# A change to a kernel

A Trainium2 kernel in Tile. Each change is traced through the code before it is run; then its result is given, and at the end why.

## The inputs

From the reference program:

~~~python
kernel_name = 'mk_adj_ffn_d1_adj_256_4eeb09'
def setup_inputs(seed: int = 0):
    np.random.seed(seed)
    _w = jnp.asarray
    def _rec_inputs():
        import jax
        import jax.numpy as jnp
        _gk = jax.random.key(seed)
        x = -0.001003 + 1 * jax.random.normal(jax.random.fold_in(_gk, 1), (3327, 256), jnp.float32)
        _w = (1.0 + jnp.arange(3327, dtype=jnp.float32)) ** -0.5
        _w = _w / _w.mean()
        _pij = jnp.clip(0.00240457 * _w[:, None] * _w[None, :], 0.0, 1.0)
        _a = jax.random.uniform(jax.random.fold_in(_gk, 2), (3327, 3327)) < _pij
        _a = jnp.logical_or(_a, jnp.eye(3327, dtype=bool))
        _af = _a.astype(jnp.float32)
        adj = _af
        return x, adj
    x, adj = _rec_inputs()
    def _L0_gnn_setup():
        import jax, jax.numpy as jnp
        import numpy as np
        N = 6144
        H = 4
        D = 64
        IN_F = 256
        OUT_F = 256
        ALPHA = 0.2
        LN_EPS = 1e-05
        ADJ_P = 0.005
        key = jax.random.key(seed)
        k1, k2, k3, k4 = jax.random.split(key, 4)
        x = jax.random.normal(k1, (N, IN_F), dtype=jnp.float32)
        u = jax.random.uniform(k2, (N, N))
        adj = (u < ADJ_P).astype(jnp.float32)
        adj = jnp.maximum(adj, jnp.eye(N, dtype=jnp.float32))
        lim_W = 1.414 * np.sqrt(6.0 / (IN_F + OUT_F))
        W = jax.random.uniform(k3, (IN_F, OUT_F), minval=-lim_W, maxval=lim_W, dtype=jnp.float32)
        lim_a = 1.414 * np.sqrt(6.0 / (2 * D + 1))
        a = jax.random.uniform(k4, (2 * D, 1), minval=-lim_a, maxval=lim_a, dtype=jnp.float32)
        gamma = jnp.ones((OUT_F,), dtype=jnp.float32)
        beta = jnp.zeros((OUT_F,), dtype=jnp.float32)
        return {'x': x, 'adj': adj, 'W': W, 'a': a, 'gamma': gamma, 'beta': beta}
    _L0_gnn_all = _L0_gnn_setup()
    _L0_gnn_in = {k: v for k, v in _L0_gnn_all.items() if k in ('W', 'a', 'gamma', 'beta', )}
    del _L0_gnn_all
    def _L0_ffn_setup():
        import jax, jax.numpy as jnp
        import numpy as np
        D_MODEL = 256
        N_EXPERTS = 16
        HIDDEN = 512
        SCALE = 0.02
        key = jax.random.key(seed)
        ks = jax.random.split(key, 5)
        x = jax.random.normal(ks[0], (4, 8192, D_MODEL), dtype=jnp.float32)
        gate_w = jax.random.normal(ks[1], (D_MODEL, N_EXPERTS), dtype=jnp.float32) * SCALE
        gate_b = jnp.zeros((N_EXPERTS,), dtype=jnp.float32)
        w1 = jax.random.normal(ks[2], (N_EXPERTS, D_MODEL, HIDDEN), dtype=jnp.float32) * SCALE
        w2 = jax.random.normal(ks[3], (N_EXPERTS, D_MODEL, HIDDEN), dtype=jnp.float32) * SCALE
        w3 = jax.random.normal(ks[4], (N_EXPERTS, HIDDEN, D_MODEL), dtype=jnp.float32) * SCALE
        return {'x': x, 'gate_w': gate_w, 'gate_b': gate_b, 'w1': w1, 'w2': w2, 'w3': w3}
    _L0_ffn_all = _L0_ffn_setup()
    _L0_ffn_in = {k: v for k, v in _L0_ffn_all.items() if k in ('gate_w', 'gate_b', 'w1', 'w2', 'w3', )}
    del _L0_ffn_all
    return {
        "x": x,
        "adj": adj,
        "L0_gnn_W": _L0_gnn_in["W"],
        "L0_gnn_a": _L0_gnn_in["a"],
        "L0_gnn_gamma": _L0_gnn_in["gamma"],
        "L0_gnn_beta": _L0_gnn_in["beta"],
        "L0_ffn_gate_w": _L0_ffn_in["gate_w"],
        "L0_ffn_gate_b": _L0_ffn_in["gate_b"],
        "L0_ffn_w1": _L0_ffn_in["w1"],
        "L0_ffn_w2": _L0_ffn_in["w2"],
        "L0_ffn_w3": _L0_ffn_in["w3"],
    }
~~~

## The kernel

This version passes the check below.

~~~python
from contextlib import ExitStack
import concourse.bass as bass
import concourse.tile as tile
from concourse import mybir
from concourse._compat import with_exitstack
from concourse.masks import make_identity
F32 = mybir.dt.float32
FR = mybir.dt.float32r
BF = mybir.dt.bfloat16
AF = mybir.ActivationFunctionType
ALU = mybir.AluOpType
AX = mybir.AxisListType
P = 128
N = 3327
NT = 26
NP = NT * P
D = 256
H = 4
DH = 64
NE = 16
HID = 512
KC = D // P
JC = HID // P
GT = 4
GROUPS = [list(range(t, min(t + GT, NT))) for t in range(0, NT, GT)]
NG = len(GROUPS)
ALPHA = 0.2
EPS = 1e-5
NEG = -9000000000000000.0
CAP = 512
CT = CAP // P
PIECES = -(-NP // CAP)
LIST = PIECES * CAP
ROW = D + 4
NONE = float(1 << 20)
I32 = mybir.dt.int32
U32 = mybir.dt.uint32
@with_exitstack
def gnn_moe(ctx: ExitStack, tc: tile.TileContext, x, adj_t, W, a, gamma, beta, gate_w, gate_b, w1, w2, w3, out):
    nc = tc.nc
    const = ctx.enter_context(tc.tile_pool(name="const", bufs=1))
    wpool = ctx.enter_context(tc.tile_pool(name="wpool", bufs=2))
    def row_broadcast(ap, size, name):
        t = const.tile([P, size], F32, name=name)
        nc.scalar.dma_start(t, bass.AP(tensor=ap.tensor, offset=ap.offset, ap=[[0, P], [1, size]]))
        return t
    X = []
    def load_x(g):
        tiles = GROUPS[g]
        xg = const.tile([P, len(tiles), D], F32, name=f"x{g}")
        r0 = tiles[0] * P
        nc.sync.dma_start(xg, x[r0:r0 + len(tiles) * P, :].rearrange("(t p) d -> p t d", p=P))
        X.append(xg)
    load_x(0)
    a_bc = row_broadcast(a, 2 * DH, "a_bc")
    w_sb = const.tile([P, KC, D + H], F32, name="w_sb")
    nc.scalar.dma_start(w_sb[:, :, :D], W.rearrange("(k p) d -> p k d", p=P))
    load_x(1)
    beta_bc = row_broadcast(beta, D, "beta_bc")
    gamma_bc = row_broadcast(gamma, D, "gamma_bc")
    gb_bc = row_broadcast(gate_b, NE, "gb_bc")
    gw_sb = const.tile([P, KC, NE], F32, name="gw_sb")
    nc.scalar.dma_start(gw_sb, gate_w.rearrange("(k p) e -> p k e", p=P))
    ident = const.tile([P, P], F32, name="ident")
    make_identity(nc, ident)
    ones = const.tile([P, P], BF, name="ones")
    nc.vector.memset(ones, 1.0)
    neg_half = const.tile([P, GT], F32, name="neg_half")
    nc.vector.memset(neg_half, -0.5)
    number = const.tile([P, NE], F32, name="number")
    nc.gpsimd.iota(number, pattern=[[1, NE]], base=0, channel_multiplier=0, allow_small_or_imprecise_dtypes=True)
    before = const.tile([P, P], BF, name="before")
    nc.gpsimd.affine_select(before, ones, pattern=[[1, P]], base=0, channel_multiplier=-1,
                            compare_op=ALU.is_gt, fill=0.0)
    token = const.tile([P, NT], I32, name="token")
    nc.gpsimd.iota(token, pattern=[[P, NT]], base=0, channel_multiplier=1)
    base = const.tile([P, NE], F32, name="base")
    nc.gpsimd.iota(base, pattern=[[LIST, NE]], base=0, channel_multiplier=0, allow_small_or_imprecise_dtypes=True)
    column = const.tile([P, P], F32, name="column")
    nc.gpsimd.iota(column, pattern=[[1, P]], base=0, channel_multiplier=0, allow_small_or_imprecise_dtypes=True)
    piece = const.tile([P, NE, CT], F32, name="piece")
    nc.gpsimd.iota(piece, pattern=[[LIST // P, NE], [1, CT]], base=0, channel_multiplier=0,
                   allow_small_or_imprecise_dtypes=True)
    code = const.tile([P, NT], F32, name="code")
    nc.gpsimd.iota(code, pattern=[[P, NT]], base=1, channel_multiplier=1, allow_small_or_imprecise_dtypes=True)
    listed = const.tile([P, NE, CT], F32, name="listed")
    nc.vector.memset(listed, 0.0)
    index = const.tile([P, NE, CT], I32, name="index")
    where = const.tile([P, NT, 2], I32, name="where")
    tot = const.tile([P, NE], BF, name="tot")
    nc.vector.memset(tot, 0.0)
    chunks = const.tile([P, NE], I32, name="chunks")
    more = const.tile([P, 1], I32, name="more")
    a_sum = const.tile([P, DH], F32, name="a_sum")
    nc.vector.tensor_add(a_sum, a_bc[:, :DH], a_bc[:, DH:])
    normed = tc.dram_tile([NP, ROW], F32, name="normed")
    WE = {}
    def load_expert(e):
        t1 = wpool.tile([P, KC, HID], F32, name="w1e")
        t2 = wpool.tile([P, KC, HID], F32, name="w2e")
        t3 = wpool.tile([P, JC, D], F32, name="w3e")
        nc.sync.dma_start(t1, w1[e].rearrange("(k p) h -> p k h", p=P))
        nc.sync.dma_start(t2, w2[e].rearrange("(k p) h -> p k h", p=P))
        nc.sync.dma_start(t3, w3[e].rearrange("(j p) o -> p j o", p=P))
        WE[e] = (t1, t2, t3)
    with ExitStack() as gnn:
        hpool = gnn.enter_context(tc.tile_pool(name="hpool", bufs=1))
        stage = gnn.enter_context(tc.tile_pool(name="stage", bufs=3))
        masks = gnn.enter_context(tc.tile_pool(name="masks", bufs=3))
        work = gnn.enter_context(tc.tile_pool(name="work", bufs=2))
        tiny = gnn.enter_context(tc.tile_pool(name="tiny", bufs=2))
        ps_agg = gnn.enter_context(tc.tile_pool(name="ps_agg", bufs=4, space=bass.MemoryType.PSUM))
        ps_tr = gnn.enter_context(tc.tile_pool(name="ps_tr", bufs=2, space=bass.MemoryType.PSUM))
        ps_mm = gnn.enter_context(tc.tile_pool(name="ps_mm", bufs=2, space=bass.MemoryType.PSUM))
        def moments(src, T, name):
            mv = tiny.tile([P, GT, 2], F32, name=f"mv_{name}")
            for t in range(T):
                st = tiny.tile([P, 6], F32, name="st", bufs=4)
                nc.vector.bn_stats(st, src[t])
                nc.vector.bn_aggr(mv[:, t, :], st)
            rs = tiny.tile([P, 2, GT], F32, name=f"rs_{name}")
            nc.vector.tensor_scalar(rs[:, 0, :T], mv[:, :T, 1], EPS, None, op0=ALU.add)
            nc.gpsimd.tensor_tensor(rs[:, 0, :T], rs[:, 0, :T], neg_half[:, :T], op=ALU.pow)
            nc.vector.scalar_tensor_tensor(rs[:, 1, :T], mv[:, :T, 0], -1.0, rs[:, 0, :T], op0=ALU.mult, op1=ALU.mult)
            return rs
        def normalize(dst, src, rs, t):
            nc.scalar.activation(dst, src, AF.Identity, bias=rs[:, 1, t:t + 1], scale=rs[:, 0, t:t + 1])
        def transposed(src):
            pt = ps_tr.tile([P, KC, P], F32, name="pt")
            for k in range(KC):
                nc.tensor.transpose(pt[:, k, :], src[:, k * P:(k + 1) * P], ident)
            return pt
        for k in range(KC):
            ha = work.tile([P, H, DH], F32, name="ha", bufs=1)
            nc.vector.tensor_tensor(ha, w_sb[:, k, :D].rearrange("p (h d) -> p h d", h=H),
                                    a_sum[:, None, :].to_broadcast([P, H, DH]), op=ALU.mult)
            nc.vector.tensor_reduce(w_sb[:, k, D:], ha, AX.X, ALU.add)
        HI, LO = [], []
        er = hpool.tile([P, NT, H], F32, name="er")
        total = hpool.tile([P, KC, NT], F32, name="total")
        def h_stage(g):
            tiles = GROUPS[g]
            T = len(tiles)
            hi = hpool.tile([P, T, D + 2], FR, name=f"hi{g}")
            lo = hpool.tile([P, T, D], FR, name=f"lo{g}")
            nc.gpsimd.memset(hi[:, :, D:].bitcast(F32), 1.0)
            rs = moments([X[g][:, t, :] for t in range(T)], T, "x")
            for t in range(T):
                n = tiles[t]
                xn = work.tile([P, D], F32, name="xn")
                normalize(xn, X[g][:, t, :], rs, t)
                pt = transposed(xn)
                xnt = work.tile([P, KC, P], F32, name="xnt")
                for k in range(KC):
                    nc.scalar.activation(xnt[:, k, :], pt[:, k, :], AF.Identity, accum_out=total[:, k, n:n + 1])
                ph = ps_mm.tile([P, D + H], F32, name="ph")
                for k in range(KC):
                    nc.tensor.matmul(ph, xnt[:, k, :], w_sb[:, k, :], start=(k == 0), stop=(k == KC - 1))
                nc.scalar.copy(hi[:, t, :D], ph[:, :D])
                nc.vector.tensor_tensor(lo[:, t, :], ph[:, :D], hi[:, t, :D].bitcast(F32), op=ALU.subtract)
                nc.vector.tensor_copy(er[:, n, :], ph[:, D:])
            nc.gpsimd.tensor_tensor(X[g], X[g], beta_bc[:, None, :].to_broadcast([P, T, D]), op=ALU.add)
            HI.append(hi)
            LO.append(lo)
        on_off = hpool.tile([P, 2, NT, H], F32, name="on_off")
        csum = hpool.tile([P, D], F32, name="csum")
        def row_terms():
            nc.vector.scalar_tensor_tensor(er, er, ALPHA, er, op0=ALU.mult, op1=ALU.max)
            top = tiny.tile([P, NT, H], F32, name="top", bufs=1)
            nc.vector.tensor_scalar(top, er, NEG, None, op0=ALU.max)
            nc.vector.tensor_tensor(on_off[:, 0], er, top, op=ALU.subtract)
            nc.vector.tensor_scalar(on_off[:, 1], top, -1.0, NEG, op0=ALU.mult, op1=ALU.add)
            nc.vector.tensor_scalar(on_off, on_off, -150.0, None, op0=ALU.max)
            nc.scalar.activation(on_off, on_off, AF.Exp)
            sums = tiny.tile([P, KC], F32, name="sums", bufs=1)
            nc.vector.tensor_reduce(sums, total, AX.X, ALU.add)
            wide = work.tile([P, KC, P], F32, name="xnt")
            nc.vector.tensor_copy(wide, sums[:, :, None].to_broadcast([P, KC, P]))
            pc = ps_mm.tile([P, D + H], F32, name="ph")
            for k in range(KC):
                nc.tensor.matmul(pc[:, :D], wide[:, k, :], w_sb[:, k, :D], start=(k == 0), stop=(k == KC - 1))
            nc.scalar.copy(csum, pc[:, :D])
        def finish(g, agg):
            tiles = GROUPS[g]
            T = len(tiles)
            def heads(ap):
                return ap[:, :, None].to_broadcast([P, T, H])
            deg = heads(agg[:, :T, D])
            c = tiny.tile([P, 2, T, H], F32, name=f"c{T}")
            den = tiny.tile([P, 2, T, H], F32, name=f"den{T}")
            for i, kind in enumerate((float(N), 0.0)):
                nc.vector.scalar_tensor_tensor(c[:, i], deg, kind, on_off[:, i, tiles[0]:tiles[0] + T, :],
                                               op0=ALU.is_equal, op1=ALU.max)
            nc.vector.tensor_tensor(den[:, 0], c[:, 0], deg, op=ALU.mult)
            nc.vector.scalar_tensor_tensor(den[:, 1], deg, float(N), c[:, 1], op0=ALU.subtract, op1=ALU.mult)
            nc.vector.tensor_sub(den[:, 0], den[:, 0], den[:, 1])
            nc.vector.reciprocal(den[:, 1], den[:, 0])
            nc.vector.tensor_sub(c[:, 0], c[:, 0], c[:, 1])
            nc.vector.tensor_mul(c, c, den[:, 1:2].to_broadcast([P, 2, T, H]))
            hp = work.tile([P, GT, D], F32, name="hp")
            for t in range(T):
                for h in range(H):
                    nc.scalar.mul(hp[:, t, h * DH:(h + 1) * DH], csum[:, h * DH:(h + 1) * DH], c[:, 1, t, h:h + 1])
            yield
            wide = [P, T * H, DH]
            hv = hp[:, :T, :].rearrange("p t (h d) -> p (t h) d", h=H)
            av = agg[:, :T, :D]
            for t in range(T):
                at = agg[:, t, :D].rearrange("p (h d) -> p h d", h=H)
                nc.vector.tensor_tensor(at, at, c[:, 0, t, :, None].to_broadcast([P, H, DH]), op=ALU.mult)
            nc.vector.tensor_add(hp[:, :T, :], hp[:, :T, :], av)
            rs = moments([hp[:, t, :] for t in range(T)], T, "hp")
            yield
            for t in range(T):
                normalize(hp[:, t, :], hp[:, t, :], rs, t)
            nc.vector.tensor_tensor(hp[:, :T, :], hp[:, :T, :], gamma_bc[:, None, :].to_broadcast([P, T, D]), op=ALU.mult)
            nc.vector.tensor_add(X[g], X[g], hp[:, :T, :])
            r0 = tiles[0] * P
            nc.sync.dma_start(out[r0:r0 + T * P, :].rearrange("(t p) d -> p t d", p=P), X[g])
            yield
            rs = moments([X[g][:, t, :] for t in range(T)], T, "x1")
            yield
            pay = work.tile([P, GT, ROW], F32, name="pay")
            xt = work.tile([P, GT, KC, P], F32, name="xt", bufs=1)
            for t in range(T):
                normalize(pay[:, t, :D], X[g][:, t, :], rs, t)
            yield
            for t in range(T):
                pt = transposed(pay[:, t, :D])
                nc.scalar.copy(xt[:, t], pt)
            yield
            pl = ps_mm.tile([P, D + H], F32, name="ph")
            for t in range(T):
                for k in range(KC):
                    nc.tensor.matmul(pl[:, t * NE:(t + 1) * NE], xt[:, t, k, :], gw_sb[:, k, :],
                                     start=(k == 0), stop=(k == KC - 1))
            lg = tiny.tile([P, T, NE], F32, name=f"lg{T}")
            nc.vector.tensor_tensor(lg, pl[:, :T * NE].rearrange("p (t e) -> p t e", e=NE),
                                    gb_bc[:, None, :].to_broadcast([P, T, NE]), op=ALU.add)
            best = tiny.tile([P, T, 8], F32, name=f"best{T}")
            who = tiny.tile([P, T, 8], U32, name=f"who{T}")
            for t in range(T):
                nc.vector.max(best[:, t, :], lg[:, t, :])
                nc.vector.max_index(who[:, t, :], best[:, t, :], lg[:, t, :])
            names = pay[:, :T, D + 2:D + 4]
            nc.vector.tensor_copy(names, who[:, :, :2])
            hot = tiny.tile([P, T, 2, NE], F32, name=f"hot{T}")
            both = tiny.tile([P, T, NE], BF, name=f"both{T}")
            nc.vector.tensor_tensor(hot, number[:, None, None, :].to_broadcast([P, T, 2, NE]),
                                    names[:, :, :, None].to_broadcast([P, T, 2, NE]), op=ALU.is_equal)
            nc.vector.tensor_add(both, hot[:, :, 0, :], hot[:, :, 1, :])
            yield
            pl = ps_mm.tile([P, D + H], F32, name="ph")
            bv = both.rearrange("p t e -> p (t e)")
            nc.tensor.matmul(pl[:, :T * NE], before, bv, start=True, stop=False)
            for s in range(1, T):
                nc.tensor.matmul(pl[:, s * NE:T * NE], ones, bv[:, :(T - s) * NE], start=False, stop=False)
            nc.tensor.matmul(pl[:, :T * NE], ones, tot[:, None, :].to_broadcast([P, T, NE]), start=False, stop=True)
            more_tot = tiny.tile([P, NE], F32, name="more_tot")
            nc.vector.tensor_reduce(more_tot, both.rearrange("p t e -> p e t"), AX.X, ALU.add)
            nc.vector.tensor_add(tot, tot, more_tot)
            gap = tiny.tile([P, 2, T], F32, name=f"gap{T}")
            nc.vector.tensor_sub(gap[:, 0], best[:, :, 1], best[:, :, 0])
            nc.scalar.activation(gap[:, 0], gap[:, 0], AF.Exp)
            nc.vector.tensor_scalar(gap[:, 1], gap[:, 0], 1.0, None, op0=ALU.add)
            nc.vector.reciprocal(pay[:, :T, D], gap[:, 1])
            nc.vector.tensor_mul(pay[:, :T, D + 1], pay[:, :T, D], gap[:, 0])
            nc.sync.dma_start(normed[r0:r0 + T * P, :].rearrange("(t p) d -> p t d", p=P), pay[:, :T, :])
            at = tiny.tile([P, T, NE], F32, name=f"at{T}")
            to = tiny.tile([P, T, 2], F32, name=f"to{T}")
            split = tiny.tile([P, 2, T, 2], I32, name=f"split{T}")
            cr = tiny.tile([P, 2, T, 2], F32, name=f"cr{T}")
            nc.vector.tensor_tensor(at, pl[:, :T * NE].rearrange("p (t e) -> p t e", e=NE),
                                    base[:, None, :].to_broadcast([P, T, NE]), op=ALU.add)
            nc.vector.tensor_tensor(hot, hot, at[:, :, None, :].to_broadcast([P, T, 2, NE]), op=ALU.mult)
            nc.vector.tensor_reduce(to, hot, AX.X, ALU.add)
            toi = where[:, tiles[0]:tiles[0] + T, :]
            nc.vector.tensor_copy(toi, to)
            nc.vector.tensor_single_scalar(split[:, 0], toi, P - 1, op=ALU.bitwise_and)
            nc.vector.tensor_single_scalar(split[:, 1], toi, 7, op=ALU.logical_shift_right)
            nc.vector.tensor_copy(cr, split)
            hc = work.tile([P, 2 * GT, P], FR, name="hc", bufs=1)
            hr = work.tile([P, 2 * GT, NE * CT], FR, name="hr", bufs=1)
            for i in range(2 * T):
                t, k = divmod(i, 2)
                nc.vector.tensor_scalar(hc[:, i, :], column, cr[:, 0, t, k:k + 1], None, op0=ALU.is_equal)
                nc.vector.tensor_scalar(hr[:, i, :], piece.rearrange("p e t -> p (e t)"), cr[:, 1, t, k:k + 1],
                                        code[:, tiles[t]:tiles[t] + 1], op0=ALU.is_equal, op1=ALU.mult)
            yield
            pl = ps_mm.tile([P, D + H], F32, name="ph")
            for i in range(2 * T):
                nc.tensor.matmul(pl[:, :NE * CT], hc[:, i, :], hr[:, i, :], start=(i == 0), stop=(i == 2 * T - 1))
            nc.vector.tensor_add(listed, listed, pl[:, :NE * CT].rearrange("p (e t) -> p e t", t=CT))
        STEPS = [(g, mg) for g in range(NG) for mg in range(NG)]
        MK = {}
        def mask(step):
            g, mg = STEPS[step]
            T, c0, ms = len(GROUPS[g]), GROUPS[g][0] * P, GROUPS[mg]
            M = len(ms)
            sg = stage.tile([P, GT, GT * P], F32, name="sg")
            mk = masks.tile([P, GT, GT * P], FR, name="mk")
            nc.sync.dma_start(
                sg[:, :M, :T * P],
                adj_t[ms[0] * P:(ms[0] + M) * P, c0:c0 + T * P].rearrange("(m p) c -> p m c", p=P))
            nc.vector.tensor_scalar(mk[:, :M, :T * P], sg[:, :M, :T * P], 0.0, None, op0=ALU.is_gt)
            MK[step] = mk
        DUE = [0, 6, 28, 46, 58, 100, 112, 138, 168]
        now = 0
        pending = []
        def proceed(until):
            while pending and pending[0][0] <= until:
                _, g, i, pieces = pending.pop(0)
                next(pieces, None)
        def begin_finish(g, agg):
            pieces = finish(g, agg)
            pending.extend((now + due, g, i, pieces) for i, due in enumerate(DUE))
            pending.sort(key=lambda p: p[:3])
        h_stage(0)
        mask(0)
        for step, (g, mg) in enumerate(STEPS):
            T, M = len(GROUPS[g]), len(GROUPS[mg])
            if g == 0 and mg + 1 < NG:
                if mg + 2 < NG:
                    load_x(mg + 2)
                h_stage(mg + 1)
            if step + 1 < len(STEPS):
                mask(step + 1)
            if mg == 0:
                pa = [ps_agg.tile([P, D + 2], F32, name="pa") for _ in range(T)]
                agg = work.tile([P, GT, D + 1], F32, name="agg")
            mk = MK.pop(step)
            order = [(m, t) for t in range(T) for m in range(M)] if mg in (0, NG - 1) else \
                [(m, t) for m in range(M) for t in range(T)]
            for m, t in order:
                proceed(now)
                first, last = mg == 0 and m == 0, mg == NG - 1 and m == M - 1
                lhs = mk[:, m, t * P:(t + 1) * P]
                nc.tensor.matmul(pa[t], lhs, HI[mg][:, m, :], start=first, stop=False)
                nc.tensor.matmul(pa[t][:, :D], lhs, LO[mg][:, m, :], start=False, stop=last)
                now += 1
                if last:
                    nc.scalar.copy(agg[:, t, :], pa[t][:, :D + 1])
            if mg == NG - 1:
                if g == 0:
                    row_terms()
                begin_finish(g, agg)
                if g in (2, 3):
                    load_expert(g - 2)
        proceed(now + max(DUE))
        empty = tiny.tile([P, NE, CT], F32, name="empty", bufs=1)
        nc.vector.tensor_scalar(empty, listed, 0.0, NONE, op0=ALU.is_equal, op1=ALU.mult)
        nc.vector.scalar_tensor_tensor(index, listed, -1.0, empty, op0=ALU.add, op1=ALU.add)
        pl = ps_mm.tile([P, D + H], F32, name="ph")
        nc.tensor.matmul(pl[:, :NE], ones, tot, start=True, stop=True)
        count = tiny.tile([P, NE], F32, name="count", bufs=1)
        nc.vector.tensor_copy(count, pl[:, :NE])
        full = tiny.tile([P, NE, PIECES], F32, name="full", bufs=1)
        edge = tiny.tile([P, PIECES], F32, name="edge", bufs=1)
        nch = tiny.tile([P, NE], F32, name="nch", bufs=1)
        mxc = tiny.tile([P, 1], F32, name="mxc", bufs=1)
        nc.gpsimd.iota(edge, pattern=[[CAP, PIECES]], base=0, channel_multiplier=0,
                       allow_small_or_imprecise_dtypes=True)
        nc.vector.tensor_tensor(full, count[:, :, None].to_broadcast([P, NE, PIECES]),
                                edge[:, None, :].to_broadcast([P, NE, PIECES]), op=ALU.is_gt)
        nc.vector.tensor_reduce(nch, full, AX.X, ALU.add)
        nc.vector.tensor_scalar(nch, nch, 1.0, None, op0=ALU.max)
        nc.vector.tensor_copy(chunks, nch)
        nc.vector.tensor_reduce(mxc, nch, AX.X, ALU.max)
        nc.vector.tensor_copy(more, mxc)
    with ExitStack() as ffn:
        keep = ffn.enter_context(tc.tile_pool(name="keep", bufs=1))
        XE = [keep.tile([P, CT, ROW], F32, name=f"xe{i}") for i in range(3)]
        for xe in XE:
            nc.gpsimd.memset(xe, 0.0)
        inp = ffn.enter_context(tc.tile_pool(name="inp", bufs=2))
        small = ffn.enter_context(tc.tile_pool(name="small", bufs=3))
        hidden = ffn.enter_context(tc.tile_pool(name="hidden", bufs=2))
        gates = ffn.enter_context(tc.tile_pool(name="gates", bufs=3))
        ps_h = ffn.enter_context(tc.tile_pool(name="ps_h", bufs=2, space=bass.MemoryType.PSUM))
        ps_y = ffn.enter_context(tc.tile_pool(name="ps_y", bufs=2, space=bass.MemoryType.PSUM))
        ps_t = ffn.enter_context(tc.tile_pool(name="ps_t", bufs=2, space=bass.MemoryType.PSUM))
        def at_rows(idx, t):
            return bass.IndirectOffsetOnAxis(ap=idx[:, t:t + 1], axis=0)
        def fetch(xe, idx, name):
            for t in range(CT):
                nc.gpsimd.indirect_dma_start(out=xe[:, t, :], out_offset=None, in_=normed, in_offset=at_rows(idx, t),
                                             bounds_check=NP - 1, oob_is_err=False)
            hit = small.tile([P, CT, 2], F32, name="hit")
            weight = small.tile([P, CT], F32, name="weight")
            nc.vector.scalar_tensor_tensor(hit, xe[:, :, D + 2:], name, xe[:, :, D:D + 2],
                                           op0=ALU.is_equal, op1=ALU.mult)
            nc.vector.tensor_reduce(weight, hit, AX.X, ALU.add)
            return xe, idx, weight
        def turned(xe):
            xt = inp.tile([P, KC, CAP], F32, name="xte")
            for k in range(KC):
                pt = ps_t.tile([P, CAP], F32, name="pt")
                for t in range(CT):
                    nc.tensor.transpose(pt[:, t * P:(t + 1) * P], xe[:, t, k * P:(k + 1) * P], ident)
                nc.scalar.copy(xt[:, k, :], pt)
            return xt
        def up(w, xt):
            t1, t2, _ = w
            hid = hidden.tile([P, JC, CAP], F32, name="hid")
            for j in range(JC):
                p1 = ps_h.tile([P, CAP], F32, name="p1")
                p2 = ps_h.tile([P, CAP], F32, name="p2")
                for p, wt in ((p1, t1), (p2, t2)):
                    for k in range(KC):
                        nc.tensor.matmul(p, wt[:, k, j * P:(j + 1) * P], xt[:, k, :],
                                         start=(k == 0), stop=(k == KC - 1))
                s = gates.tile([P, CAP], F32, name="s")
                nc.scalar.activation(s, p1, AF.Silu)
                nc.vector.tensor_mul(hid[:, j, :], s, p2)
            return hid
        def down(w, hid, idx, weight):
            done = []
            for t in range(CT):
                py = ps_y.tile([P, D], F32, name="py")
                for j in range(JC):
                    nc.tensor.matmul(py, hid[:, j, t * P:(t + 1) * P], w[2][:, j, :],
                                     start=(j == 0), stop=(j == JC - 1))
                y = gates.tile([P, D], F32, name="y", bufs=6)
                nc.vector.tensor_scalar(y, py, weight[:, t:t + 1], None, op0=ALU.mult)
                i = nc.gpsimd.indirect_dma_start(out=out, out_offset=at_rows(idx, t), in_=y, in_offset=None,
                                                 bounds_check=NP - 1, oob_is_err=False, compute_op=ALU.add)
                for earlier in done:
                    tc.declare_no_dep(i.ins, earlier.ins, reason="rows of different tokens")
                done.append(i)
        def begin(e):
            return fetch(XE[e % 3], index[:, e, :], float(e))
        ready = {e: begin(e) for e in range(2)}
        xt = turned(ready[0][0])
        for e in range(NE):
            hid = up(WE[e], xt)
            if 0 < e < NE - 1:
                load_expert(e + 1)
            if e + 2 < NE:
                ready[e + 2] = begin(e + 2)
            if e + 1 < NE:
                xt = turned(ready[e + 1][0])
            down(WE[e], hid, *ready.pop(e)[1:])
        many = nc.values_load(more[0:1, 0:1], min_val=1, max_val=PIECES)
        with tc.If(many > 1):
            lists = tc.dram_tile([NE * LIST, 1], I32, name="lists")
            blank = keep.tile([P, NE * LIST // P], I32, name="blank")
            nc.gpsimd.memset(blank, 1 << 20)
            nc.sync.dma_start(lists.rearrange("(p q) c -> p (q c)", p=P), blank)
            scattered = []
            for n in range(NT):
                for k in range(2):
                    i = nc.gpsimd.indirect_dma_start(
                        out=lists, out_offset=bass.IndirectOffsetOnAxis(ap=where[:, n, k:k + 1], axis=0),
                        in_=token[:, n:n + 1], in_offset=None)
                    for earlier in scattered:
                        tc.declare_no_dep(i.ins, earlier.ins, reason="different places")
                    scattered.append(i)
            with tc.For_i(0, NE) as e:
                w = (wpool.tile([P, KC, HID], F32, name="w1e"), wpool.tile([P, KC, HID], F32, name="w2e"),
                     wpool.tile([P, JC, D], F32, name="w3e"))
                nc.sync.dma_start(w[0], w1[bass.ds(e, 1)].rearrange("o (k p) h -> p (o k) h", p=P))
                nc.sync.dma_start(w[1], w2[bass.ds(e, 1)].rearrange("o (k p) h -> p (o k) h", p=P))
                nc.sync.dma_start(w[2], w3[bass.ds(e, 1)].rearrange("o (j p) d -> p (o j) d", p=P))
                n = nc.values_load(chunks[0:1, bass.ds(e, 1)], min_val=1, max_val=PIECES)
                with tc.For_i(1, n) as i:
                    idx = small.tile([P, CT], I32, name="idx")
                    nc.sync.dma_start(idx, lists[bass.ds(e * LIST + i * CAP, CAP)].rearrange("(t p) c -> p (t c)", p=P))
                    xe, idx, weight = fetch(XE[0], idx, number[:, bass.ds(e, 1)])
                    down(w, up(w, turned(xe)), idx, weight)
_PRE = "L0_"
_INS = ["gnn_W", "gnn_a", "gnn_gamma", "gnn_beta", "ffn_gate_w", "ffn_gate_b", "ffn_w1", "ffn_w2", "ffn_w3"]
def kernel(**inputs):
    import numpy as np
    import concourse.bacc as bacc
    from concourse.bass_utils import run_bass_kernel_spmd
    x = np.zeros((NP, D), np.float32)
    x[:N] = np.asarray(inputs["x"])
    adj_t = np.zeros((NP, NP), np.float32)
    adj_t[:N, :N] = np.asarray(inputs["adj"]).T
    host = {"x": x, "adj_t": adj_t}
    for name in _INS:
        host[name] = np.ascontiguousarray(inputs[_PRE + name])
    nc = bacc.Bacc("TRN2", target_bir_lowering=False, num_devices=1)
    arrays, args = {}, []
    for name, v in host.items():
        arrays[f"in_{name}"] = v
        args.append(nc.dram_tensor(f"in_{name}", v.shape, mybir.dt.from_np(v.dtype), kind="ExternalInput").ap())
    args.append(nc.dram_tensor("out_0", (NP, D), F32, kind="ExternalOutput").ap())
    with tile.TileContext(nc) as tc:
        gnn_moe(tc, *args)
    r = run_bass_kernel_spmd(nc, [arrays], core_ids=[0])
    return r.results[0]["out_0"][:N]
~~~

## The check

Each version is built for the chip and then run in the instruction-level simulator with its race detector on. The run must end, and the outputs must be finite and agree with the reference within bounds. A version can fail by a data race, a semaphore race, a deadlock, NaN or inf, wrong values, a read of memory that it has not written, or a refusal by the build. The simulator fills memory that was never written with NaN and refuses most reads of bytes that still belong to an earlier tile. Tile gives a tile its slot at its first write; tiles of one tag take their slots in the order in which the code first writes them, while other ready work may be reordered; a deadlock over slots is found when the kernel is built.

## Change 1, to the kernel above

~~~diff
--- before.py
+++ after.py
@@ -29,6 +29,7 @@
 NEG = -9000000000000000.0
 CAP = 512
 CT = CAP // P
+WIDTHS = [384, 416, 448, 480, 512]
 PIECES = -(-NP // CAP)
 LIST = PIECES * CAP
 ROW = D + 4
@@ -91,6 +92,7 @@
     nc.vector.memset(tot, 0.0)
     chunks = const.tile([P, NE], I32, name="chunks")
     more = const.tile([P, 1], I32, name="more")
+    width = const.tile([P, 2, NE], I32, name="width")
     a_sum = const.tile([P, DH], F32, name="a_sum")
     nc.vector.tensor_add(a_sum, a_bc[:, :DH], a_bc[:, DH:])
     normed = tc.dram_tile([NP, ROW], F32, name="normed")
@@ -354,6 +356,16 @@
         nc.tensor.matmul(pl[:, :NE], ones, tot, start=True, stop=True)
         count = tiny.tile([P, NE], F32, name="count", bufs=1)
         nc.vector.tensor_copy(count, pl[:, :NE])
+        bounds = tiny.tile([P, len(WIDTHS) - 1], F32, name="bounds", bufs=1)
+        over = tiny.tile([P, NE, len(WIDTHS) - 1], F32, name="over", bufs=1)
+        widthf = tiny.tile([P, 2, NE], F32, name="widthf", bufs=1)
+        nc.gpsimd.iota(bounds, pattern=[[WIDTHS[1] - WIDTHS[0], len(WIDTHS) - 1]], base=WIDTHS[0], channel_multiplier=0,
+                       allow_small_or_imprecise_dtypes=True)
+        nc.vector.tensor_tensor(over, count[:, :, None].to_broadcast([P, NE, len(WIDTHS) - 1]),
+                                bounds[:, None, :].to_broadcast([P, NE, len(WIDTHS) - 1]), op=ALU.is_gt)
+        nc.vector.tensor_reduce(widthf[:, 0], over, AX.X, ALU.add)
+        nc.vector.tensor_scalar(widthf[:, 1], count, float(CAP - P), None, op0=ALU.is_gt)
+        nc.vector.tensor_copy(width, widthf)
         full = tiny.tile([P, NE, PIECES], F32, name="full", bufs=1)
         edge = tiny.tile([P, PIECES], F32, name="edge", bufs=1)
         nch = tiny.tile([P, NE], F32, name="nch", bufs=1)
@@ -399,27 +411,39 @@
                     nc.tensor.transpose(pt[:, t * P:(t + 1) * P], xe[:, t, k * P:(k + 1) * P], ident)
                 nc.scalar.copy(xt[:, k, :], pt)
             return xt
-        def up(w, xt):
+        for pool, names in ((ps_h, (("p1", CAP), ("p2", CAP))), (ps_y, (("py", D),))):
+            for name, size in names:
+                for _ in range(2):
+                    nc.vector.memset(pool.tile([P, size], F32, name=name), 0.0)
+        def arms(choice, n):
+            if choice is None:
+                yield n - 1
+            else:
+                yield from tc.Switch({mybir.EngineType.PE: choice}, n)
+        def up(w, xt, choice=None):
             t1, t2, _ = w
             hid = hidden.tile([P, JC, CAP], F32, name="hid")
             for j in range(JC):
                 p1 = ps_h.tile([P, CAP], F32, name="p1")
                 p2 = ps_h.tile([P, CAP], F32, name="p2")
-                for p, wt in ((p1, t1), (p2, t2)):
-                    for k in range(KC):
-                        nc.tensor.matmul(p, wt[:, k, j * P:(j + 1) * P], xt[:, k, :],
-                                         start=(k == 0), stop=(k == KC - 1))
+                for case in arms(choice, len(WIDTHS)):
+                    cols = WIDTHS[case]
+                    for p, wt in ((p1, t1), (p2, t2)):
+                        for k in range(KC):
+                            nc.tensor.matmul(p[:, :cols], wt[:, k, j * P:(j + 1) * P], xt[:, k, :cols],
+                                             start=(k == 0), stop=(k == KC - 1))
                 s = gates.tile([P, CAP], F32, name="s")
                 nc.scalar.activation(s, p1, AF.Silu)
                 nc.vector.tensor_mul(hid[:, j, :], s, p2)
             return hid
-        def down(w, hid, idx, weight):
+        def down(w, hid, idx, weight, choice=None):
             done = []
             for t in range(CT):
                 py = ps_y.tile([P, D], F32, name="py")
-                for j in range(JC):
-                    nc.tensor.matmul(py, hid[:, j, t * P:(t + 1) * P], w[2][:, j, :],
-                                     start=(j == 0), stop=(j == JC - 1))
+                for case in arms(choice if t == CT - 1 else None, 2):
+                    for j in range(JC if case else 0):
+                        nc.tensor.matmul(py, hid[:, j, t * P:(t + 1) * P], w[2][:, j, :],
+                                         start=(j == 0), stop=(j == JC - 1))
                 y = gates.tile([P, D], F32, name="y", bufs=6)
                 nc.vector.tensor_scalar(y, py, weight[:, t:t + 1], None, op0=ALU.mult)
                 i = nc.gpsimd.indirect_dma_start(out=out, out_offset=at_rows(idx, t), in_=y, in_offset=None,
@@ -429,17 +453,19 @@
                 done.append(i)
         def begin(e):
             return fetch(XE[e % 3], index[:, e, :], float(e))
+        def choice(i, e, top):
+            return nc.tensor.value_load(width[0:1, i, e:e + 1], min_val=0, max_val=top)
         ready = {e: begin(e) for e in range(2)}
         xt = turned(ready[0][0])
         for e in range(NE):
-            hid = up(WE[e], xt)
+            hid = up(WE[e], xt, choice(0, e, len(WIDTHS) - 1))
             if 0 < e < NE - 1:
                 load_expert(e + 1)
             if e + 2 < NE:
                 ready[e + 2] = begin(e + 2)
             if e + 1 < NE:
                 xt = turned(ready[e + 1][0])
-            down(WE[e], hid, *ready.pop(e)[1:])
+            down(WE[e], hid, *ready.pop(e)[1:], choice(1, e, 1))
         many = nc.values_load(more[0:1, 0:1], min_val=1, max_val=PIECES)
         with tc.If(many > 1):
             lists = tc.dram_tile([NE * LIST, 1], I32, name="lists")
~~~

### Trace

1. The hunks in order.
   - `WIDTHS = [384, 416, 448, 480, 512]` is added.
   - `width` is a new const tile, [P, 2, NE] int32, 128 bytes per partition.
   - After `count`, the tiles `bounds`, `over` and `widthf` are filled, and `width` is cast from `widthf`.
   - Before `up`, six PSUM tiles are zeroed: tags `p1` and `p2` twice each in `ps_h`, and `py` twice in `ps_y`.
   - `arms` wraps `tc.Switch` on the PE engine.
   - `up` narrows its matmuls to `[:cols]`, inside five arms.
   - `down` puts the matmuls of t = 3 inside two arms, and arm 0 is empty.
   - `choice` loads a PE register from `width`. The static expert loop passes it; the overflow loop does not.

2. Are the values in `width` right? The iota has step 32, base 384 and 4 entries, giving 384, 416, 448, 480. `over` has shape [P, 16, 4], and the reduce over X gives 0 to 4.
   - Count 384 exceeds none: arm 0, 384 columns.
   - Count 385 exceeds one: arm 1, 416 columns.
   - Count 481 or more: arm 4, 512 columns.
   - `widthf[:, 1]` is 1 when count > 512 − 128 = 384, which is exactly when t = 3 holds a real row.

   The values are small integers, so the casts are exact, and the index logic closes.

3. Are the new operands legal? `bounds` is an iota into SBUF on GpSimd, the form `edge` already has. `over` is fp32 with both inputs in SBUF and starting at partition 0, so no quadrant differs. `widthf` is written in both halves before `tensor_copy(width, widthf)`. `width` is in `const`, so it outlives the `gnn` pools. The added bytes are a few hundred per partition. Nothing here is refused by a rule in the Trainium skill.

4. PSUM space. `ps_h` has two tags with 2 slots each, 4 banks. `ps_y` has 2 and `ps_t` has 2, for 8 of 8. The memset tiles use the same tags and sizes as the later ones, so no bank is added. The memsets are fp32 on VectorE, which may write PSUM. The earlier pools `ps_agg`, `ps_tr` and `ps_mm` used these banks, and Tile orders the memsets after their last readers.

5. Does the six-tile preamble hold slots for ever? Each tile is written once and never read, so its release depends only on its memset. The third `p1`, made in `up(0)` at j = 0, can take slot 0 after that. There is no cycle.

6. Accumulation bits in the arms. Each arm runs k = 0 with `start=True` and k = 1 with `stop=True` on the same columns of one bank. In the Trainium skill's page on PSUM, the first matmul clears the bits of the bank and overwrites only the columns it writes; bytes it does not write keep their old data. The product in `[:cols]` is therefore right, and columns from `cols` to 511 are untouched by this tile's matmuls.

7. Who reads those untouched columns? `nc.scalar.activation(s, p1, AF.Silu)` takes all 512 columns, and `nc.vector.tensor_mul(hid[:, j, :], s, p2)` does likewise.

   For e = 0, j = 0, suppose the count is 416 or less but above 384: arm 1, cols = 416. Columns 416 to 511 of this `p1` have no writer under this tile. Their last writer is the memset, which wrote through a different tile of tag `p1`. At j = 2 the slot's earlier owner is the tile of j = 0, and the tail is again bytes of an earlier tile. From e = 1 on, with a wider expert before a narrower one, the tail holds that expert's silu argument.

   The physical bytes are finite, so the zeroing answers the NaN fill. Does it also answer the ownership rule? The check refuses most reads of bytes that still belong to an earlier tile. The memset tiles are separate `pool.tile(...)` objects, and no line writes the tail under the new `p1`.

8. Is a narrow arm really taken? There are 3327 tokens with two choices each, 6654 entries over 16 experts, a mean of about 416. Arm 4 everywhere would need every count above 480, or at least 7696 entries, more than exist. So some expert takes an arm with cols ≤ 480 for certain, whatever the routing. The tail read in step 7 therefore happens in every run.

9. `down` at t = 3. With count ≤ 384 arm 0 issues nothing, since `range(JC if case else 0)` is empty. `nc.vector.tensor_scalar(y, py, weight[:, t:t + 1], ...)` still reads all of `py`, which this tile never wrote. This is the same fault over a whole tile, though it needs an expert with at most 384 tokens. That is likely given 16 unequal counts around 416.

10. Would the values matter if the read were allowed? Rows of `hid` beyond the count feed only outputs whose `index` entry is at least NONE − 1. That exceeds `bounds_check=NP - 1` and is dropped by the scatter. Each column of `hid` contributes only to its own row, because the contraction is over the hidden dimension. The stale data is finite, so the stored output would be correct. Wrong values and NaN are not the expected failure.

11. Ordering across the arms. The consumer of `p1` must wait for whichever arm ran, and the slot's previous readers must finish before any arm's matmul. `tc.Switch` is not shown in detail. The notes describe only conditional blocks as discrete units whose semaphores Tile handles. The printed lines show no PE access outside that tracking. `value_load` on the PE reads `width` after the cast, as a tracked read. How the Switch balances semaphores in an empty arm is left out here.

12. The overflow path. `up(w, turned(xe))` and `down(w, ..., weight)` pass None, so `arms` yields 4 and then 1: 512 columns and full matmuls. It is unchanged in effect, and skipped unless some count passes 512.

13. Weighing. The arithmetic and the discarded rows are sound, so the output would agree if the stale bytes could be read. The read of `p1[:, cols:]` and `p2[:, cols:]` belongs to earlier tiles and is certain on every schedule by step 8. The read of the unwritten `py` comes after it. The up-front memsets initialise the banks but not the later tiles. The forecast is a refusal in the simulator at the first narrow expert's Silu read. The remaining doubt is whether ownership is tracked down to those columns, and how Switch behaves.

Verdict before the run: it reads memory that it has not written, or goes out of bounds (chance of passing: 24 in 100).

### Result

The version read memory that it had not written, or went out of bounds.

~~~text
RuntimeError: Attempt to read data for psum tensor p1_3604 (id: 136) accessed memory that's potentially conflicting with
  - p1_3537 (line 417, id: 128)
~~~

## Trying a fix

Step 7 found this. `p1_3604` (id 136) is the tile read through `up`'s full-width `p1`; `p1_3537` (line 417, id 128) is a tile of the zeroing loop. Step 9's `py` has the same slip. The zeroed tiles must themselves stay in use, which also needs no repeated memsets.

~~~diff
--- before.py
+++ after.py
@@ -412,8 +412,8 @@
                 nc.scalar.copy(xt[:, k, :], pt)
             return xt
-        for pool, names in ((ps_h, (("p1", CAP), ("p2", CAP))), (ps_y, (("py", D),))):
-            for name, size in names:
-                for _ in range(2):
-                    nc.vector.memset(pool.tile([P, size], F32, name=name), 0.0)
+        P1, P2, PY = ([pool.tile([P, size], F32, name=name) for _ in range(2)]
+                      for pool, name, size in ((ps_h, "p1", CAP), (ps_h, "p2", CAP), (ps_y, "py", D)))
+        for held in P1 + P2 + PY:
+            nc.vector.memset(held, 0.0)
         def arms(choice, n):
             if choice is None:
@@ -425,6 +425,5 @@
             hid = hidden.tile([P, JC, CAP], F32, name="hid")
             for j in range(JC):
-                p1 = ps_h.tile([P, CAP], F32, name="p1")
-                p2 = ps_h.tile([P, CAP], F32, name="p2")
+                p1, p2 = P1[j % 2], P2[j % 2]
                 for case in arms(choice, len(WIDTHS)):
                     cols = WIDTHS[case]
@@ -440,5 +439,5 @@
             done = []
             for t in range(CT):
-                py = ps_y.tile([P, D], F32, name="py")
+                py = PY[t % 2]
                 for case in arms(choice if t == CT - 1 else None, 2):
                     for j in range(JC if case else 0):
~~~

Six tiles are zeroed once and used by every expert, so the tail columns and a skipped `py` hold finite bytes of the same tile, and their rows are dropped by the scatter. Each tag has two tiles for two slots, so PSUM stays at 8 banks and no slot is awaited. The new risk is dependency tracking of long-lived PSUM tiles across the arms and the overflow loops. `XE[0]` already crosses those loops, so only the behaviour of `tc.Switch` leaves real doubt. Chance of passing: 77 in 100.

The patched version passed the check.

The pass confirms that reading tiles zeroed under their own name is accepted, and that `tc.Switch` builds and runs here; the patched version was not run on a chip. The patch removes the ownership fault that the check reports and keeps narrow arms and two-deep alternation. It still reads leftover finite bytes in the tail and in a skipped `py`, and their rows are still dropped, so it quiets the check and does not mend wrong outputs. "Must themselves stay in use" is too strong: zeroing each new tile's unwritten part before the arms would also give it a writer. The `py` hunk was not tested alone.

## Why change 1 failed

The deciding rule, stated by the check, is that most reads of bytes still belonging to an earlier tile are refused, as this read of `p1` was. A shared tag or slot does not hand initialised bytes on to the next tile. Before the change, the matmuls wrote all 512 columns of `p1` and `p2` and all of `py` before any reader ran.

On a chip the old bytes are finite. They reach only rows past the expert's count, whose `index` entries of at least 1048575 exceed `NP - 1`, so the scatter drops them. Only the checker objects, by the code; not run on a chip.

The trace in hindsight. The forecast was right. Step 7 decided it, with step 8 making it certain, although its count is slightly off. The kernel also routes the zero row that pads `x` to NP = 3328 rows, so `count` sums to 6656 and not 6654. That is still below the 16 × 481 = 7696 that full width everywhere would need, so the conclusion of step 8 holds.

The result settles the doubt in step 13 about ownership: it is tracked down to the unwritten columns. The conflict with a memset's tile shows that expert 0 was likely already narrow, since full-width tiles of that expert would have overwritten the zeroed bytes.

Step 9's second fault, the empty arm leaving `py` unwritten, was not reached. The patched version still skips those matmuls, but reads the persistent, zeroed `PY` tile. Step 11 rested on how `tc.Switch` handles semaphores, which is not printed; the patched version keeps `arms` unchanged and passes.

To carry over. When the writes of a tile are narrowed or skipped, as here the matmuls by a runtime choice, while the reader still takes the full tile, check that the unwritten part was initialised through the same tile object, and not through an earlier tile of the same tag and slot.
